# Decoupling the LoRA-delta matmul of the weight quantiser from the rest of a piece's loads: separate adapter loads, a larger step credit, an earlier matmul and an even spread of the vector steps

A Trainium2 kernel in raw Bass, reviewed for correctness before it was run.

## The reference

~~~python
import numpy as np
import jax
import jax.numpy as jnp
def _softmax(x, axis=-1):
    return jax.nn.softmax(x, axis=axis)
def _gelu(x):
    return jax.nn.gelu(x, approximate=True)
def _silu(x):
    return jax.nn.silu(x)
def _sigmoid(x):
    return jax.nn.sigmoid(x)
def _layernorm(x, axis=-1, eps=1e-05):
    m = jnp.mean(x, axis=axis, keepdims=True)
    v = jnp.var(x, axis=axis, keepdims=True)
    return (x - m) / jnp.sqrt(v + eps)
def _scatter_add(tgt, idx, src, axis=0):
    return tgt.at[idx].add(src)
def _segment_sum(src, seg, n):
    return jax.ops.segment_sum(src, seg, n)
kernel_name = 'mk_cond_resid_d2_seqx_r4_99b236'
def setup_inputs(seed: int=0):
    np.random.seed(seed)
    _w = jnp.asarray
    def _rec_inputs():
        import jax
        import jax.numpy as jnp
        _rk = jax.random.key(seed)
        x = 7.22e-05 + 1 * jax.random.normal(jax.random.fold_in(_rk, 1), (32, 64, 1024), jnp.float32)
        _lenS = 64 - jax.random.randint(jax.random.fold_in(_rk, 7), (32,), 0, max(1, 64 // 4) + 1, jnp.int32)
        _lenS2 = 64 - jax.random.randint(jax.random.fold_in(_rk, 8), (32,), 0, max(1, 64 // 4) + 1, jnp.int32)
        itok_B_2_6 = jax.random.randint(jax.random.fold_in(_rk, 11), (32,), 2, 7, jnp.int32)
        condB_codebook = -0.0625 + 0.715345 * jax.random.normal(jax.random.fold_in(_rk, 12), (32,), jnp.float32)
        return (x, itok_B_2_6, condB_codebook)
    x, itok_B_2_6, condB_codebook = _rec_inputs()
    def _L0_cond_setup():
        import jax, jax.numpy as jnp
        import numpy as np
        B, N, H, F = (4, 128, 1024, 2752)
        L, R, RANK = (1, 16, 16)
        SCALE = 0.5
        key = jax.random.key(seed)
        ks = jax.random.split(key, 12)
        nrm = lambda k, shape, fan: jax.random.normal(k, shape, jnp.float32) * fan ** (-0.5)
        inp = {'x': jax.random.normal(ks[0], (B, N, H), jnp.float32), 'W_gate': nrm(ks[1], (F, H), H), 'W_up': nrm(ks[2], (F, H), H), 'W_down': nrm(ks[3], (H, F), F), 'A_gate': nrm(ks[4], (L, R, RANK, H), H), 'B_gate': nrm(ks[5], (L, R, F, RANK), RANK), 'A_up': nrm(ks[6], (L, R, RANK, H), H), 'B_up': nrm(ks[7], (L, R, F, RANK), RANK), 'A_down': nrm(ks[8], (L, R, RANK, F), F), 'B_down': nrm(ks[9], (L, R, H, RANK), RANK), 'lora_indices': jax.random.randint(ks[10], (B,), 0, R), 'layer_idx': 0}
        return inp
    _L0_cond_all = _L0_cond_setup()
    _L0_cond_in = {k: v for k, v in _L0_cond_all.items() if k in ('W_gate', 'W_up', 'W_down', 'A_gate', 'B_gate', 'A_up', 'B_up', 'A_down', 'B_down')}
    del _L0_cond_all
    def _L1_cond_setup():
        import jax, jax.numpy as jnp
        import numpy as np
        GROUP = 128
        LORA_ALPHA = 32.0
        LORA_RANK = 64
        key = jax.random.key(seed)
        k1, k2, k3, k4 = jax.random.split(key, 4)
        O, I = (1024, 1024)
        x = jax.random.normal(k1, (4, 512, I), dtype=jnp.float32)
        weight = jax.random.normal(k2, (O, I), dtype=jnp.float32) * 0.02
        wg = weight.reshape(O, I // GROUP, GROUP)
        scale_log = jnp.log(jnp.clip(jnp.max(jnp.abs(wg), axis=2, keepdims=True), 1e-05))
        codebook = jnp.array([-1.0, -0.25, 0.0, 1.0], dtype=jnp.float32)
        lora_A = jax.random.normal(k3, (LORA_RANK, I), dtype=jnp.float32) * 0.02
        lora_B = jax.random.normal(k4, (O, LORA_RANK), dtype=jnp.float32) * 0.02
        return {'x': x, 'weight': weight, 'scale_log': scale_log, 'codebook': codebook, 'lora_A': lora_A, 'lora_B': lora_B}
    _L1_cond_all = _L1_cond_setup()
    _L1_cond_in = {k: v for k, v in _L1_cond_all.items() if k in ('weight', 'scale_log', 'lora_A', 'lora_B')}
    del _L1_cond_all
    return {'x': x, 'itok_B_2_6': itok_B_2_6, 'condB_codebook': condB_codebook, 'L0_cond_W_gate': _L0_cond_in['W_gate'], 'L0_cond_W_up': _L0_cond_in['W_up'], 'L0_cond_W_down': _L0_cond_in['W_down'], 'L0_cond_A_gate': _L0_cond_in['A_gate'], 'L0_cond_B_gate': _L0_cond_in['B_gate'], 'L0_cond_A_up': _L0_cond_in['A_up'], 'L0_cond_B_up': _L0_cond_in['B_up'], 'L0_cond_A_down': _L0_cond_in['A_down'], 'L0_cond_B_down': _L0_cond_in['B_down'], 'L1_cond_weight': _L1_cond_in['weight'], 'L1_cond_scale_log': _L1_cond_in['scale_log'], 'L1_cond_lora_A': _L1_cond_in['lora_A'], 'L1_cond_lora_B': _L1_cond_in['lora_B']}
def reference(x, itok_B_2_6, condB_codebook, L0_cond_W_gate, L0_cond_W_up, L0_cond_W_down, L0_cond_A_gate, L0_cond_B_gate, L0_cond_A_up, L0_cond_B_up, L0_cond_A_down, L0_cond_B_down, L1_cond_weight, L1_cond_scale_log, L1_cond_lora_A, L1_cond_lora_B):
    import jax
    import jax.numpy as jnp
    def _L0_cond_ref(x, W_gate, W_up, W_down, A_gate, B_gate, A_up, B_up, A_down, B_down, lora_indices, layer_idx):
        import jax, jax.numpy as jnp
        import numpy as np
        B, N, H, F = (4, 128, 1024, 2752)
        L, R, RANK = (1, 16, 16)
        SCALE = 0.5
        def lora_add(base, inp, A, B):
            Ab = A[layer_idx][lora_indices]
            Bb = B[layer_idx][lora_indices]
            t = jnp.einsum('bri,bni->bnr', Ab, inp)
            return base + jnp.einsum('bor,bnr->bno', Bb, t) * SCALE
        gate = lora_add(jnp.einsum('bnh,fh->bnf', x, W_gate), x, A_gate, B_gate)
        up = lora_add(jnp.einsum('bnh,fh->bnf', x, W_up), x, A_up, B_up)
        act = jax.nn.silu(gate) * up
        down = lora_add(jnp.einsum('bnf,hf->bnh', act, W_down), act, A_down, B_down)
        return down
    def _L1_cond_ref(x, weight, scale_log, codebook, lora_A, lora_B):
        import jax, jax.numpy as jnp
        import numpy as np
        GROUP = 128
        LORA_ALPHA = 32.0
        LORA_RANK = 64
        O, I = weight.shape
        lora_delta = lora_B @ lora_A * (LORA_ALPHA / LORA_RANK)
        cb = codebook / jnp.clip(jnp.max(jnp.abs(codebook)), 1e-08)
        scale = jnp.exp(scale_log)
        wg = (weight + lora_delta).reshape(O, I // GROUP, GROUP)
        normalized = wg / scale
        thresholds = (cb[:-1] + cb[1:]) * 0.5
        idx = jnp.searchsorted(thresholds, normalized, side='left')
        quantized = cb[idx]
        w = jax.lax.stop_gradient(quantized - normalized) + normalized
        w_q = (w * scale).reshape(O, I)
        w_eff = w_q + lora_delta
        return x @ w_eff.T
    x = x + _L0_cond_ref(x, L0_cond_W_gate, L0_cond_W_up, L0_cond_W_down, L0_cond_A_gate, L0_cond_B_gate, L0_cond_A_up, L0_cond_B_up, L0_cond_A_down, L0_cond_B_down, itok_B_2_6, 0)
    x = x + _L1_cond_ref(x, L1_cond_weight, L1_cond_scale_log, condB_codebook, L1_cond_lora_A, L1_cond_lora_B)
    return x
_drawn_inputs = setup_inputs
def setup_inputs(seed=0):
    import zlib
    import numpy as np
    out = dict(_drawn_inputs(seed))
    spreads = {}
    factors = {}
    for name, (base, spread) in spreads.items():
        noise = np.random.default_rng([zlib.crc32(name.encode()), seed]).standard_normal(out[name].shape)
        drawn = base * np.exp(spread * noise) if base else spread * noise
        out[name] = jnp.asarray(drawn.astype(out[name].dtype))
    for name, factor in factors.items():
        out[name] = (out[name] * factor).astype(out[name].dtype)
    return out
~~~

## The kernel before

This version passed the check below.

Parts that the change does not touch are left out, as marked.

~~~python
import concourse.bass as bass
from concourse import mybir
from contextlib import ExitStack
F32 = mybir.dt.float32
F32R = mybir.dt.float32r
I32 = mybir.dt.int32
U8 = mybir.dt.uint8
ALU = mybir.AluOpType
ACT = mybir.ActivationFunctionType
AX = mybir.AxisListType
P = 128
BATCH, SEQ, H = 32, 64, 1024
F = 2752
RANK, NADAPT = 16, 16
LRANK = 64
NCODE = 32
TG = 512
NG = BATCH * SEQ // TG
BG = TG // SEQ
NPAIR = BG // 2
KT = H // P
NT = F // P
FREST = F - NT * P
FT = NT + 1
FC = 3
HT = H // P
UNIT = KT * P
U_A, U_P = 0, 2
U_M = U_P + 2 * NT
U_AD = U_M + 1
U_D = U_AD + FC
U_FFN = U_D + FC * HT
SLOTS = 4
LN_B = FT + HT
PIECES = [(256 * i, 256) for i in range(5)] + [(1280, 384), (1664, 384)]
QCOLS = sum(w for _, w in PIECES)
QW = max(w for _, w in PIECES)
NQ = len(PIECES) * NG
assert QCOLS * NG == KT * H and U_FFN % SLOTS == 0
NPIECE = len(PIECES)
BUFFERS = 2
MID = NCODE // 2
QSTEPS = 5 + 2 * (NCODE - 1) + 4
HALF = float(0.5)
LOG2E = 1.4426950408889634
LN2_HI, LN2_LO = 0.693359375, -2.12194440e-4
EXP_POLY = [1.9875691500e-4, 1.3981999507e-3, 8.3334519073e-3, 4.1665795894e-2, 1.6666665459e-1,
            5.0000001201e-1]
ROUND = 12582912.0
def build(nc, x_in, idx_in, code_in, w_in, agu_in, bgu_in, ad_in, bd_in, qw_in, slog_in, qa_in, qb_in,
          mask_gu_in, mask_d_in, out):
    ctx = ExitStack()
    with ctx:
        def sb(name, shape, dt=F32):
            return ctx.enter_context(nc.sbuf_tensor(name, shape, dt))
        def sem(name):
            return ctx.enter_context(nc.semaphore(name))
        def dram(name, shape):
            return nc.dram_tensor(name, shape, F32, kind="Internal").ap()
# ... lines 60 to 90 left out
        q_mask = sb("q_mask", [P, 6, QW], U8)
        q_a = sb("q_a", [LRANK, P])
        q_b = sb("q_b", [LRANK, QW])
        code = sb("code", [P, NCODE])
        small = sb("small", [P, NCODE])
# ... lines 96 to 102 left out
        def bank(name):
            return ctx.enter_context(nc.psum_tensor(name, [P, TG], F32))
        gate_ps = [bank("gate_ps0"), bank("gate_ps1")]
        up_ps = [bank("up_ps0"), bank("up_ps1")]
        t_ps = bank("t_ps")
        out_ps = [bank("out_ps0"), bank("out_ps1")]
        q_ps = bank("q_ps")
        code_ps = q_ps[:, QW:QW + NCODE]
        idx_loaded, code_loaded, masks_loaded = sem("idx_loaded"), sem("code_loaded"), sem("masks_loaded")
        slog_loaded, scale_stored = sem("slog_loaded"), sem("scale_stored")
        a_gathered, b_gathered, d_gathered = sem("a_gathered"), sem("b_gathered"), sem("d_gathered")
        w_loaded = [sem("w_loaded0"), sem("w_loaded1")]
        x_loaded = [sem("x_loaded0"), sem("x_loaded1")]
        b_loaded, q_loaded = sem("b_loaded"), sem("q_loaded")
        w_rounded, w_split = sem("w_rounded"), sem("w_split")
        x_rounded, x_split = sem("x_rounded"), sem("x_split")
        b_rounded, b_split = sem("b_rounded"), sem("b_split")
        silu_done, act_rounded = sem("silu_done"), sem("act_rounded")
        prod_done, act_split, evac_done = sem("prod_done"), sem("act_split"), sem("evac_done")
        t_masked_s, t_rounded_s, t_rest_s = sem("t_masked_s"), sem("t_rounded_s"), sem("t_rest_s")
        t_hi_placed, t_lo_placed = sem("t_hi_placed"), sem("t_lo_placed")
        xsum_done = sem("xsum_done")
        x1_stored, x1_free = sem("x1_stored"), sem("x1_free")
        unit_done, x_used, delta_done = sem("unit_done"), sem("x_used"), sem("delta_done")
        q_step, weff_stored, piece_stored = sem("q_step"), sem("weff_stored"), sem("piece_stored")
        setup_step, idx_ready, code_ready, scale_ready = (sem("setup_step"), sem("idx_ready"),
                                                          sem("code_ready"), sem("scale_ready"))
        def loop(engine, end):
            return nc.Fori(0, end, engines=[engine.engine], hint_back_edge=True)
        block = ctx.enter_context(nc.Block())
        @block.sync
        def _(sp):
            def wait(semaphore, value):
                sp.wait_ge(semaphore, value)
                sp.nop(nofuse=True)
            def load_unit(c, half, src):
                if half is not None:
                    wait(w_split, half * 2 + (c - 1))
                sp.dma_start(w_raw[:, c % 2, :], src).then_inc(w_loaded[c % 2], 16)
            def a_gu(g, s):
                return agu_g[bass.ds(g, 1), s, :, :, :, :].rearrange("a p m b n -> (a p) (m b n)")
            def a_d(g, s):
                return ad_g[bass.ds(g, 1), s, :, :, :].rearrange("a p b n -> (a p) (b n)")
            def w_eff(o):
                return weff_d[:, :, o * P:(o + 1) * P]
            def load_x(m, j, src):
                if not isinstance(m, int) or m >= 2:
                    wait(x_split, m - 1)
                sp.dma_start(x_raw[:, j % 2, :], src[:, j, :]).then_inc(x_loaded[j % 2], 16)
            def load_b(n, src, width):
                wait(b_split, n + 1)
                for c in range(3):
                    sp.dma_start(b_raw[32 * c:32 * c + 32, :, 0:width], src).then_inc(b_loaded, 16)
            def adapter(g, b):
                return bass.ds(sp.value_load(idx[0:1, bass.ds(g * BG + b, 1)], min_val=0, max_val=NADAPT - 1), 1)
            def gather_a(g, s, b, one):
                sp.dma_start(agu_g[bass.ds(g, 1), bass.ds(s, 1), :, :, b, :].rearrange("a s p m n -> (a s p) m n"),
                             agu_in[one, :, :, :].rearrange("a p m n -> (a p) m n")).then_inc(a_gathered, 16)
            def gather_b(g, s, b, one):
                rows, pair = slice(b % 2 * RANK, b % 2 * RANK + RANK), bass.ds(s * 2 + b // 2, 1)
                sp.dma_start(bgu_g[bass.ds(g, 1), :, rows, pair, :].rearrange("a t k c n -> (a t) (k c) n"),
                             bgu_in[one, :, :, :].rearrange("a t k n -> (a t) k n")).then_inc(b_gathered, 16)
            def gather_d(g, s, b, one):
                rows, pair = slice(b % 2 * RANK, b % 2 * RANK + RANK), bass.ds(s * 2 + b // 2, 1)
                sp.dma_start(ad_g[bass.ds(g, 1), :, :, bass.ds(s * 4 + b, 1), :].rearrange("a t p b n -> (a t) p (b n)"),
                             ad_in[one, :, :, :].rearrange("a t p n -> (a t) p n")).then_inc(d_gathered, 16)
# ... lines 169 to 171 left out
            for j in range(2):
                load_x(j, j, x_in[0, :, :, :])
            wait(idx_ready, 1)
            for b in range(BG):
                gather_a(0, b // 4, b % 4, adapter(0, b))
            for b in range(BG):
                gather_b(0, b // 4, b % 4, adapter(0, b))
            wait(a_gathered, 16 * BG)
            for s in range(2):
                load_unit(U_A + s, None, a_gu(0, s))
# ... lines 182 to 191 left out
            def ffn(g, last):
                half = g * (U_FFN // 2)
                def before(c):
# ... lines 195 to 200 left out
                    if 50 <= c <= 71 and (c - 50) % 3 == 0:
                        j = (c - 50) // 3
                        if last:
                            if j == 0:
                                wait(x1_stored, 16 * HT)
                            load_x((g + 1) * KT + j, j, x1_d[0, :, :, :])
                        else:
# ... lines 208 to 222 left out
                unit(4)
                wait(b_gathered, (g + 1) * (16 * BG))
                unit(5)
                wait(d_gathered, (g + 1) * (2 * 16 * BG))
                with loop(sp, 2) as i:
                    for k in range(16):
                        if k % 4 == 2 and not last:
                            one = adapter(g + 1, i * 4 + k // 4)
                            gather_a(g + 1, i, k // 4, one)
                            gather_b(g + 1, i, k // 4, one)
                            gather_d(g + 1, i, k // 4, one)
                        if k % 2 == 1:
                            q = i * 8 + (k + 1) // 2
                            load_b(g * LN_B + q,
                                   bgu_g[bass.ds(g, 1), bass.ds(q, 1), :, :, :].rearrange("a t r c n -> (a t r) c n"), 2 * P)
                        load_unit(6 + k, half + i * 8,
                                  w_in[bass.ds(i * 16 + (6 + k - U_P), 1), :, :].rearrange("a p n -> (a p) n"))
                for c in range(38, U_FFN):
                    unit(c)
                if not last:
                    wait(a_gathered, (g + 2) * (16 * BG))
                for c in range(U_FFN, U_FFN + SLOTS):
                    if last:
                        wait_w_eff(c - U_FFN)
                    unit(c)
            def wait_w_eff(o):
                after = sum(at % H >= (o + 1) * P for at, _ in PIECES[-2:])
                wait(weff_stored, 16 * (NQ - after))
            def second(g, last):
                half = NG * (U_FFN // 2) + g * (HT // 2)
                m = (NG + 1) * KT + g * KT
                if not last:
                    wait(x1_stored, (g + 2) * (16 * HT))
                    src = x1_d[bass.ds(g + 1, 1), :, :, :].rearrange("a p k n -> (a p) k n")
                    load_x(m, 0, src)
                    load_x(m + 1, 1, src)
                for c in range(SLOTS, HT):
                    wait_w_eff(c)
                    load_unit(c, half, w_eff(c))
                if not last:
                    for c in range(SLOTS):
                        load_unit(HT + c, half, w_eff(c))
                    for j in range(2, KT):
                        load_x(m + j, j, src)
            with loop(sp, NG - 1) as g:
                ffn(g, False)
            ffn(NG - 1, True)
            with loop(sp, NG - 1) as g:
                second(g, False)
            second(NG - 1, True)
        @block.gpsimd
        def _(pool):
            def wait(semaphore, value):
                pool.wait_ge(semaphore, value)
                pool.nop(nofuse=True)
            pool.sem_inc(x1_free, BUFFERS)
            pool.sem_inc(piece_stored, 1)
            pool.dma_start(code[:, :], code_in[0:1, :].to_broadcast([P, NCODE])).then_inc(code_loaded, 16)
            pool.dma_start(q_scale[:, 0:KT * H // P], slog_in).then_inc(slog_loaded, 16)
            pool.dma_start(mask_gu[:, :], mask_gu_in).then_inc(masks_loaded, 16)
            pool.dma_start(mask_d[:, :], mask_d_in).then_inc(masks_loaded, 16)
            wait(scale_ready, 1)
            pool.dma_start(scale_d[0, :, :], q_scale[:, 0:KT * H // P]).then_inc(scale_stored, 16)
            pool.dma_start(scale_d[1, :, :], q_recip[:, 0:KT * H // P]).then_inc(scale_stored, 16)
            wait(scale_stored, 32)
            scale_row = scale_d.rearrange("a p n -> a (p n)")
            weff_flat = weff_d.rearrange("p k n -> p (k n)")
            def load_piece(g, i):
                at, width = PIECES[i]
                pos = bass.ds(g * QCOLS + at, width)
                pool.dma_start(q_a[:, :], qa_in[:, bass.ds(g * 8 + at // 256, 1), :].rearrange("r a n -> r (a n)")).then_inc(q_loaded, 16)
                pool.dma_start(q_b[:, 0:width], qb_in[:, at:at + width]).then_inc(q_loaded, 16)
                pool.dma_start(q_w[:, 0:width], qw_in[:, pos]).then_inc(q_loaded, 16)
                for r, buffer in ((1, q_recip), (0, q_scale)):
                    pool.dma_start(buffer[:, 0:width], scale_row[r:r + 1, pos].to_broadcast([P, width])).then_inc(q_loaded, 16)
            def store_x1(n, j, dst):
                wait(evac_done, n + 1 + BUFFERS)
                pool.dma_start(dst, x1[:, j % 2, :]).then_inc(x1_stored, 16)
                wait(x1_stored, n * 16 + 16)
                pool.sem_inc(x1_free, 1)
            def piece(g, last, i):
                n, (at, width) = g * NPIECE + i, PIECES[i]
                wait(q_step, n * QSTEPS + (QSTEPS + 1))
                if i + 1 < NPIECE:
                    load_piece(g, i + 1)
                elif not last:
                    load_piece(g + 1, 0)
                pool.dma_start(weff_flat[:, bass.ds(g * QCOLS + at, width)], q_acc[:, 0:width]).then_inc(weff_stored, 16)
                wait(weff_stored, n * 16 + 16)
                pool.sem_inc(piece_stored, 1)
            def ffn(g, last):
                for i in range(5):
                    piece(g, last, i)
                for j in range(HT):
                    store_x1(g * HT + j, j, x1_d[bass.ds(g, 1), :, j, :].rearrange("a p n -> (a p) n"))
                    if j % 4 == 3:
                        piece(g, last, 5 + j // 4)
            def second(g):
                for o in range(HT):
                    store_x1(NG * HT + g * HT + o, o, out[bass.ds(g, 1), o, :, :].rearrange("a p n -> (a p) n"))
            load_piece(0, 0)
            with loop(pool, NG - 1) as g:
                ffn(g, False)
            ffn(NG - 1, True)
            with loop(pool, NG) as g:
                second(g)
            wait(x1_stored, 16 * 2 * NG * HT)
        @block.scalar
        def _(act):
# ... lines 332 to 336 left out
            def round_x(m, j, half, evac):
                act.wait_ge(x_loaded[j % 2], 16 * (half + (j // 2 + 1)))
                if evac:
                    act.wait_ge(evac_done, m - KT + 1 + BUFFERS)
                return copy(x_hi[:, j:j + 1, :] if isinstance(j, int) else x_hi[:, j, :], x_raw[:, j % 2:j % 2 + 1, :])
            def round_b(n, width):
                act.wait_ge(b_loaded, n * 48 + 48)
                copy(b_stack[:, :, 0:width], b_raw[:, :, 0:width]).then_inc(b_rounded, 1)
            def place_t(n, half_rows, dst):
                act.wait_ge(t_masked_s, n + 1)
# ... lines 347 to 375 left out
            def ffn(g):
# ... lines 377 to 413 left out
                with loop(act, 2) as it:
                    for k in range(12):
# ... lines 416 to 418 left out
                        if k % 3 == 2:
                            j = it * 4 + k // 3
                            act.wait_ge(x_loaded[(k // 3) % 2], 16 * ((g + 1) * 4 + it * 2 + (k // 3 // 2 + 1)))
                            act.wait_ge(evac_done, g * HT + j + (1 + BUFFERS))
                            copy(x_hi[:, bass.ds(j, 1), :], x_raw[:, (k // 3) % 2:(k // 3) % 2 + 1, :]).then_inc(x_rounded, 1)
                        round_unit(52 + k, half + it * 6)
            def second(g, last):
                base, half = NG * U_FFN + g * HT, NG * (U_FFN // 2) + g * (HT // 2)
                m = (NG + 1) * KT + g * KT
                for v in range(HT):
                    if v == HT - 1 and not last:
                        for k in range(KT - 1):
                            act.wait_ge(x_used, g * (KT - 1) + (k + 1))
                            round_x(m + k, k, (NG + 1) * 4 + g * 4, True).then_inc(x_rounded, 1)
                    act.wait_ge(unit_done, base + (v + 1))
                    if v == HT - 1 and not last:
                        round_x(m + v, v, (NG + 1) * 4 + g * 4, True).then_inc(x_rounded, 1)
                    if v < HT - SLOTS or not last:
                        round_unit(SLOTS + v, half)
            with loop(act, NG) as g:
                ffn(g)
            with loop(act, NG - 1) as g:
                second(g, False)
            second(NG - 1, True)
        @block.vector
        def _(dve):
            def step(n, ins):
                ins.then_inc(setup_step, 1)
                dve.wait_ge(setup_step, n)
            for credited in (prod_done, act_split, evac_done):
                dve.sem_inc(credited, BUFFERS)
            dve.sem_inc(b_split, 1)
            dve.sem_inc(q_step, 1)
            dve.wait_ge(idx_loaded, 16)
            n = 0
            chain = []
            fa, fb = idx_f[:, 0, :], idx_f[:, 1, :]
            chain.append(lambda: nc.vector.tensor_copy(fa, idx_raw[:, :]))
            chain.append(lambda: nc.vector.tensor_scalar(fb, fa, 0.0, float(NADAPT), ALU.is_lt, ALU.mult))
            chain.append(lambda: nc.vector.tensor_tensor(fa, fa, fb, ALU.add))
            chain.append(lambda: nc.vector.tensor_scalar(fb, fa, 0.0, float(NADAPT - 1), ALU.max, ALU.min))
            for n, make in enumerate(chain):
                step(n + 1, make())
            nc.vector.tensor_copy(idx[:, :], fb).then_inc(idx_ready, 1)
            def split_unit(c, u):
                dve.wait_ge(w_rounded, u + 1)
                nc.vector.tensor_tensor(w_lo[:, c % SLOTS, :], w_raw[:, c % 2, :], f32(w_hi[:, c % SLOTS, :]),
                                        ALU.subtract).then_inc(w_split, 1)
            def split_x(m, j, at):
                dve.wait_ge(x_rounded, m + 1)
                nc.vector.tensor_tensor(x_lo[:, at, :], x_raw[:, j % 2:j % 2 + 1, :], f32(x_hi[:, at, :]),
                                        ALU.subtract).then_inc(x_split, 1)
            def split_b(n, width):
                rows = slice(2 * RANK, 4 * RANK)
                dve.wait_ge(b_rounded, n + 1)
                nc.vector.tensor_tensor(b_stack[rows, :, 0:width], b_raw[rows, :, 0:width],
                                        f32(b_stack[rows, :, 0:width]), ALU.subtract).then_inc(b_split, 1)
            for j in range(2):
                split_x(j, j, slice(j, j + 1))
# ... lines 478 to 511 left out
            STT = nc.vector.scalar_tensor_tensor
# ... lines 513 to 538 left out
            step(n + 1, nc.vector.tensor_tensor(sx, sp_, s2, ALU.mult))
            nc.vector.reciprocal(q_recip[:, 0:w], sx).then_inc(scale_ready, 1)
            def piece_steps(n, width):
                delta, w, acc = q_delta[:, 0:width], q_w[:, 0:width], q_acc[:, 0:width]
                steps = []
                def add(make, after=None, before=None):
                    at = len(steps)
                    need = at if after is None else after
                    def run():
                        if before:
                            before()
                        if need > 0:
                            dve.wait_ge(q_step, n * QSTEPS + (need + 1))
                        make().then_inc(q_step, 1)
                    steps.append(run)
                def inputs():
                    dve.wait_ge(q_loaded, n * 80 + 80)
                    dve.wait_ge(delta_done, n + 1)
                add(lambda: nc.vector.tensor_scalar(delta, q_ps[:, 0:width], HALF, None, ALU.mult), before=inputs)
                add(lambda: nc.vector.tensor_tensor(w, w, delta, ALU.add))
                add(lambda: nc.vector.tensor_tensor(w, w, q_recip[:, 0:width], ALU.mult))
                add(lambda: nc.vector.tensor_copy(q_acc2[:, 0:width], code[:, MID:MID + 1].to_broadcast([P, width])),
                    after=0)
                add(lambda: nc.vector.tensor_copy(acc, code[:, 0:1].to_broadcast([P, width])), after=0,
                    before=lambda: dve.wait_ge(piece_stored, n + 1))
                chains = ((acc, 0), (q_acc2[:, 0:width], MID))
                def above(chain, i, after):
                    first = chains[chain][1]
                    add(lambda: nc.vector.tensor_scalar(q_mask[:, 2 * (i % 3) + chain, 0:width], w,
                                                        thr[:, first + i + 1:first + i + 2], None, ALU.is_gt), after=after)
                def take(chain, i, before=None):
                    target, first = chains[chain]
                    code_of = code_ps[:, first + i + 1:first + i + 2]
                    add(lambda: nc.vector.copy_predicated(target, q_mask[:, 2 * (i % 3) + chain, 0:width],
                                                          code_of.to_broadcast([P, width])), after=0, before=before)
                def settle():
                    at = len(steps)
                    def run():
                        dve.wait_ge(q_step, n * QSTEPS + (at + 1))
                        dve.nop(nofuse=True)
                    return run
                above(0, 0, len(steps))
                above(1, 0, 0)
                for i in range(MID - 1):
                    if i + 1 < MID - 1:
                        above(0, i + 1, 0)
                        above(1, i + 1, len(steps) - 1)
                        take(0, i)
                    else:
                        take(0, i, settle())
                    take(1, i)
                add(lambda: nc.vector.tensor_scalar(q_mask[:, 2 * ((MID - 1) % 3), 0:width], w,
                                                    thr[:, MID:MID + 1], None, ALU.is_gt))
                add(lambda: nc.vector.copy_predicated(acc, q_mask[:, 2 * ((MID - 1) % 3), 0:width],
                                                      q_acc2[:, 0:width]), after=0, before=settle())
                add(lambda: nc.vector.tensor_tensor(acc, acc, w, ALU.subtract))
                add(lambda: nc.vector.tensor_tensor(acc, acc, w, ALU.add))
                add(lambda: nc.vector.tensor_tensor(acc, acc, q_scale[:, 0:width], ALU.mult))
                add(lambda: nc.vector.tensor_tensor(acc, acc, delta, ALU.add))
                assert len(steps) == QSTEPS
                return steps
            def share(steps, k, of):
                for run in steps[QSTEPS * k // of:QSTEPS * (k + 1) // of]:
                    run()
            def place_t(n, mask, src, dst, pairs):
# ... lines 604 to 615 left out
            LO = slice(4 * RANK, 6 * RANK)
# ... lines 617 to 624 left out
            def product(q, k):
                dve.wait_ge(silu_done, q + 1)
                nc.vector.tensor_tensor(gated[:, k % 2, :], gated[:, k % 2, :], up_ps[k % 2][:, :],
                                        ALU.mult).then_inc(prod_done, 1)
            def split_act(q, k, at):
                dve.wait_ge(act_rounded, q + 1)
                nc.vector.tensor_tensor(act_lo[:, at, :], gated[:, k % 2:k % 2 + 1, :], f32(act_hi[:, at, :]),
                                        ALU.subtract).then_inc(act_split, 1)
            def residual(n, j, at):
                dve.wait_ge(x1_free, n + 1)
                nc.vector.tensor_tensor(x1[:, j % 2:j % 2 + 1, :], f32(x_hi[:, at, :]), f32(x_lo[:, at, :]),
                                        ALU.add).then_inc(xsum_done, 1)
            def evacuate(n, j):
# ... lines 638 to 641 left out
            def ffn(g):
# ... lines 643 to 649 left out
                place_gu(g)
                split_unit(5, base + 5)
                with loop(dve, 5) as i:
                    steps = piece_steps(g * NPIECE + i, 256)
                    for k in range(8):
                        dve.wait_ge(unit_done, base + i * 8 + (3 + k))
                        if k % 2 == 1:
                            q = i * 4 + k // 2
                            product(g * FT + q, k // 2)
                            split_b(g * LN_B + q + 1, 2 * P)
                            split_act(g * FT + q, k // 2, bass.ds(q, 1))
                        split_unit(6 + k, base + i * 8 + (6 + k))
                        if k >= 1:
                            share(steps, k - 1, 7)
                done(42)
                split_unit(46, base + 46)
                done(43)
                product(g * FT + 20, 0)
                split_b(g * LN_B + 21, 2 * P)
                split_act(g * FT + 20, 0, slice(20, 21))
                split_unit(47, base + 47)
                done(44)
                dve.wait_ge(silu_done, g * FT + 22)
                nc.vector.tensor_tensor(gated[0:FREST, 1, :], gated[FREST:P, 1, :], gate_ps[1][FREST:P, :],
                                        ALU.mult).then_inc(prod_done, 1)
                dve.wait_ge(act_rounded, g * FT + 22)
# ... lines 676 to 684 left out
                with loop(dve, 2) as it:
                    steps = piece_steps(g * NPIECE + it + 5, PIECES[5][1])
                    for k in range(12):
                        j = it * 4 + k // 3
                        if k % 3 == 2:
                            residual(g * HT + j, k // 3, bass.ds(j, 1))
                        dve.wait_ge(unit_done, base + it * 12 + (U_D + 1 + k))
                        if k % 3 == 0:
                            split_b(g * LN_B + FT + j, P)
                        if k % 3 == 2:
                            evacuate(g * HT + j, k // 3)
                            split_x((g + 1) * KT + j, k // 3, bass.ds(j, 1))
                        split_unit(52 + k, base + it * 12 + (52 + k))
                        if k >= 2:
                            share(steps, k - 2, 10)
            def second(g, last):
                base = NG * U_FFN + g * HT
                m = (NG + 1) * KT + g * KT
                for v in range(HT):
                    n = NG * HT + g * HT + v
                    if v == HT - 1 and not last:
                        for k in range(KT - 1):
                            split_x(m + k, k, slice(k, k + 1))
                    residual(n, v, slice(v, v + 1))
                    dve.wait_ge(unit_done, base + (v + 1))
                    evacuate(n, v)
                    if v == HT - 1 and not last:
                        split_x(m + v, v, slice(v, v + 1))
                    if v < HT - SLOTS or not last:
                        split_unit(SLOTS + v, base + SLOTS + v)
            with loop(dve, NG) as g:
# ... lines 716 to 720 left out
        def _(pe):
            mm = nc.tensor.matmul
            def three(out_ap, w_hi_ap, w_lo_ap, m_hi, m_lo, start, stop=False):
                mm(out_ap, w_hi_ap, m_hi, start=start, stop=False)
                mm(out_ap, w_hi_ap, m_lo, start=False, stop=False)
                return mm(out_ap, w_lo_ap, m_hi, start=False, stop=stop)
            def unit(slot, out_ap, moving, start=True, stop=False, tiles=KT, wait=None, mark=None):
                for k in range(tiles):
                    if wait:
                        wait(k)
                    m_hi, m_lo = moving(k)
                    n = m_hi.shape[0]
                    cols = slice(k * P, (k + 1) * P)
                    last = three(out_ap, w_hi[0:n, slot, cols], w_lo[0:n, slot, cols], m_hi, m_lo,
                                 start and k == 0, stop and k == tiles - 1)
                    if mark:
                        mark(k, last)
                return last
            def x_moving(k):
                return x_hi[:, k, :], x_lo[:, k, :]
            def lora(out_tile, b_ap, t_ap, stop=True):
                for pair in range(NPAIR):
                    last = mm(out_tile[:, pair * P:(pair + 1) * P], b_ap[:, pair, :], t_ap[:, pair, :],
                              start=False, stop=stop and pair == NPAIR - 1)
                return last
            def delta(n, width):
                pe.wait_ge(q_loaded, n * 80 + 80)
                mm(q_ps[:, 0:width], q_a[:, :], q_b[:, 0:width], start=True, stop=True).then_inc(delta_done, 1)
            def pair(base, c, q, k, n_b, first=None):
                pe.wait_ge(w_split, base + c + 1)
                pe.wait_ge(prod_done, q + 1)
                unit(c % SLOTS, gate_ps[k % 2][:, :], x_moving)
                pe.wait_ge(b_split, n_b + 2)
                if first is not None:
                    pe.wait_ge(t_hi_placed, 2 * first + 1)
                    pe.wait_ge(t_lo_placed, 2 * first + 1)
                lora(gate_ps[k % 2], b_stack[:, :, 0:P], t_gu[:, 0, :, :]).then_inc(unit_done, 1)
            def pair_up(base, c, k):
                pe.wait_ge(w_split, base + c + 1)
                unit(c % SLOTS, up_ps[k % 2][:, :], x_moving)
                lora(up_ps[k % 2], b_stack[:, :, P:2 * P], t_gu[:, 1, :, :]).then_inc(unit_done, 1)
            def ffn(g):
                base = g * U_FFN
                for s in range(2):
                    pe.wait_ge(w_split, base + s + 1)
                    cols = slice(s * TG // 2, (s + 1) * TG // 2)
                    for k in range(KT):
                        if s == 0:
                            pe.wait_ge(x_split, g * KT + (k + 1))
                        last = three(t_ps[:, cols], w_hi[:, s, k::KT], w_lo[:, s, k::KT], x_hi[:, k, cols],
                                     x_lo[:, k, cols], k == 0, k == KT - 1)
                    last.then_inc(unit_done, 1)
                with loop(pe, 5) as i:
                    for k in range(8):
                        if k == 2:
                            delta(g * NPIECE + i, 256)
                        if k % 2 == 0:
                            pair(base + i * 8, 2 + k, g * FT + i * 4 + k // 2, k // 2, g * LN_B + i * 4 + k // 2,
                                 g if k == 0 else None)
                        else:
                            pair_up(base + i * 8, 2 + k, k // 2)
                pair(base, 42, g * FT + 20, 0, g * LN_B + 20)
                pair_up(base, 43, 0)
                pe.wait_ge(w_split, base + U_M + 1)
                pe.wait_ge(prod_done, g * FT + NT + 1)
                unit(U_M % SLOTS, gate_ps[1][:, :], x_moving)
                pe.wait_ge(b_split, g * LN_B + FT + 1)
                lora(gate_ps[1], b_stack[:, :, 0:P], t_gu[:, 0, :, :], stop=False)
                lora(gate_ps[1], b_stack[:, :, P:2 * P], t_gu[:, 1, :, :]).then_inc(unit_done, 1)
                def act_moving(t):
                    rows = FREST if t == NT else P
                    return act_hi[0:rows, t, :], act_lo[0:rows, t, :]
                for s in range(FC):
                    c = U_AD + s
                    pe.wait_ge(w_split, base + c + 1)
                    for k in range(min(KT, FT - s * KT)):
                        t = s * KT + k
                        m_hi, m_lo = act_moving(t)
                        n = m_hi.shape[0]
                        pe.wait_ge(act_split, g * FT + (t + 1 + BUFFERS))
                        last = three(t_ps[:, :], w_hi[0:n, c % SLOTS, k::KT], w_lo[0:n, c % SLOTS, k::KT], m_hi, m_lo,
                                     t == 0, t == FT - 1)
                    last.then_inc(unit_done, 1)
                with loop(pe, 2) as it:
                    for k in range(12):
# ... lines 806 to 808 left out
                        n = g * HT + it * 4 + jj
                        pe.wait_ge(w_split, base + it * 12 + (c + 1))
                        if s == 0:
                            pe.wait_ge(evac_done, n + 1)
                        last = unit(c % SLOTS, out_ps[jj % 2][:, :], lambda k: act_moving(s * KT + k), start=s == 0,
                                    tiles=min(KT, FT - s * KT))
                        if s == 2:
                            if k == 2:
                                pe.wait_ge(t_hi_placed, 2 * g + 2)
                                pe.wait_ge(t_lo_placed, 2 * g + 2)
                            pe.wait_ge(b_split, g * LN_B + it * 4 + (FT + jj + 2))
                            last = lora(out_ps[jj % 2], b_stack[:, :, 0:P], t_d[:, :, :])
                        last.then_inc(unit_done, 1)
                        if k == 3:
                            delta(g * NPIECE + it + 5, PIECES[5][1])
            def second(g):
                base = NG * U_FFN + g * HT
                for o in range(HT):
                    pe.wait_ge(w_split, base + o + 1)
                    pe.wait_ge(evac_done, g * HT + (NG * HT + o + 1))
                    def wait(k):
                        pe.wait_ge(x_split, NG * KT + g * KT + (k + 1))
                    def mark(k, last):
                        if k < KT - 1:
                            last.then_inc(x_used, 1)
                    unit(o % SLOTS, out_ps[o % 2][:, :], x_moving, stop=True, wait=wait if o == 0 else None,
                         mark=mark if o == HT - 1 else None).then_inc(unit_done, 1)
            with loop(pe, NG) as g:
                ffn(g)
            with loop(pe, NG) as g:
                second(g)
def kernel(**inputs):
# ... lines 841 to 854 left out
    FP = FC * KT * P
# ... lines 856 to 890 left out
    aps = {n: nc.dram_tensor(n, a.shape, mybir.dt.from_np(a.dtype), kind="ExternalInput").ap()
           for n, a in arrays.items()}
    out = nc.dram_tensor("out", [NG, HT, P, TG], F32, kind="ExternalOutput").ap()
# ... lines 894 to 897 left out
~~~

## The change

The quantised second-layer weight is built in 28 pieces of 71 vector steps each, hidden under the FFN matmuls. The change gives the adapter operands `q_a` and `q_b` their own semaphore, `q_ab_loaded`, so that they can be fetched as soon as the previous delta matmul has consumed them. The delta for the next piece can then run once the first vector step has copied the previous delta out of `q_ps`. With the delta ready earlier, the vector steps are spread over all 8 or 12 slots of a loop trip instead of 7 or 10. `q_step` is credited with a whole piece so that the tensor engine can wait on a point inside the previous piece.

~~~diff
--- before.py
+++ after.py
@@ -112,9 +112,9 @@
         slog_loaded, scale_stored = sem("slog_loaded"), sem("scale_stored")
         a_gathered, b_gathered, d_gathered = sem("a_gathered"), sem("b_gathered"), sem("d_gathered")
         w_loaded = [sem("w_loaded0"), sem("w_loaded1")]
         x_loaded = [sem("x_loaded0"), sem("x_loaded1")]
-        b_loaded, q_loaded = sem("b_loaded"), sem("q_loaded")
+        b_loaded, q_loaded, q_ab_loaded = sem("b_loaded"), sem("q_loaded"), sem("q_ab_loaded")
         w_rounded, w_split = sem("w_rounded"), sem("w_split")
         x_rounded, x_split = sem("x_rounded"), sem("x_split")
         b_rounded, b_split = sem("b_rounded"), sem("b_split")
         silu_done, act_rounded = sem("silu_done"), sem("act_rounded")
@@ -274,10 +274,15 @@
         def _(pool):
             def wait(semaphore, value):
                 pool.wait_ge(semaphore, value)
                 pool.nop(nofuse=True)
+            def load_adapter(g, i):
+                at, width = PIECES[i]
+                pool.dma_start(q_a[:, :], qa_in[:, bass.ds(g * 8 + at // 256, 1), :].rearrange("r a n -> r (a n)")).then_inc(q_ab_loaded, 16)
+                pool.dma_start(q_b[:, 0:width], qb_in[:, at:at + width]).then_inc(q_ab_loaded, 16)
             pool.sem_inc(x1_free, BUFFERS)
             pool.sem_inc(piece_stored, 1)
+            load_adapter(0, 0)
             pool.dma_start(code[:, :], code_in[0:1, :].to_broadcast([P, NCODE])).then_inc(code_loaded, 16)
             pool.dma_start(q_scale[:, 0:KT * H // P], slog_in).then_inc(slog_loaded, 16)
             pool.dma_start(mask_gu[:, :], mask_gu_in).then_inc(masks_loaded, 16)
             pool.dma_start(mask_d[:, :], mask_d_in).then_inc(masks_loaded, 16)
@@ -289,10 +294,8 @@
             weff_flat = weff_d.rearrange("p k n -> p (k n)")
             def load_piece(g, i):
                 at, width = PIECES[i]
                 pos = bass.ds(g * QCOLS + at, width)
-                pool.dma_start(q_a[:, :], qa_in[:, bass.ds(g * 8 + at // 256, 1), :].rearrange("r a n -> r (a n)")).then_inc(q_loaded, 16)
-                pool.dma_start(q_b[:, 0:width], qb_in[:, at:at + width]).then_inc(q_loaded, 16)
                 pool.dma_start(q_w[:, 0:width], qw_in[:, pos]).then_inc(q_loaded, 16)
                 for r, buffer in ((1, q_recip), (0, q_scale)):
                     pool.dma_start(buffer[:, 0:width], scale_row[r:r + 1, pos].to_broadcast([P, width])).then_inc(q_loaded, 16)
             def store_x1(n, j, dst):
@@ -301,13 +304,15 @@
                 wait(x1_stored, n * 16 + 16)
                 pool.sem_inc(x1_free, 1)
             def piece(g, last, i):
                 n, (at, width) = g * NPIECE + i, PIECES[i]
-                wait(q_step, n * QSTEPS + (QSTEPS + 1))
-                if i + 1 < NPIECE:
-                    load_piece(g, i + 1)
-                elif not last:
-                    load_piece(g + 1, 0)
+                more, after = i + 1 < NPIECE or not last, (g, i + 1) if i + 1 < NPIECE else (g + 1, 0)
+                if more:
+                    wait(delta_done, n + 1)
+                    load_adapter(*after)
+                wait(q_step, n * QSTEPS + 2 * QSTEPS)
+                if more:
+                    load_piece(*after)
                 pool.dma_start(weff_flat[:, bass.ds(g * QCOLS + at, width)], q_acc[:, 0:width]).then_inc(weff_stored, 16)
                 wait(weff_stored, n * 16 + 16)
                 pool.sem_inc(piece_stored, 1)
             def ffn(g, last):
@@ -447,9 +452,9 @@
                 dve.wait_ge(setup_step, n)
             for credited in (prod_done, act_split, evac_done):
                 dve.sem_inc(credited, BUFFERS)
             dve.sem_inc(b_split, 1)
-            dve.sem_inc(q_step, 1)
+            dve.sem_inc(q_step, QSTEPS)
             dve.wait_ge(idx_loaded, 16)
             n = 0
             chain = []
             fa, fb = idx_f[:, 0, :], idx_f[:, 1, :]
@@ -547,13 +552,13 @@
                     def run():
                         if before:
                             before()
                         if need > 0:
-                            dve.wait_ge(q_step, n * QSTEPS + (need + 1))
+                            dve.wait_ge(q_step, n * QSTEPS + (need + QSTEPS))
                         make().then_inc(q_step, 1)
                     steps.append(run)
                 def inputs():
-                    dve.wait_ge(q_loaded, n * 80 + 80)
+                    dve.wait_ge(q_loaded, n * 48 + 48)
                     dve.wait_ge(delta_done, n + 1)
                 add(lambda: nc.vector.tensor_scalar(delta, q_ps[:, 0:width], HALF, None, ALU.mult), before=inputs)
                 add(lambda: nc.vector.tensor_tensor(w, w, delta, ALU.add))
                 add(lambda: nc.vector.tensor_tensor(w, w, q_recip[:, 0:width], ALU.mult))
@@ -573,9 +578,9 @@
                                                           code_of.to_broadcast([P, width])), after=0, before=before)
                 def settle():
                     at = len(steps)
                     def run():
-                        dve.wait_ge(q_step, n * QSTEPS + (at + 1))
+                        dve.wait_ge(q_step, n * QSTEPS + (at + QSTEPS))
                         dve.nop(nofuse=True)
                     return run
                 above(0, 0, len(steps))
                 above(1, 0, 0)
@@ -658,10 +663,9 @@
                             product(g * FT + q, k // 2)
                             split_b(g * LN_B + q + 1, 2 * P)
                             split_act(g * FT + q, k // 2, bass.ds(q, 1))
                         split_unit(6 + k, base + i * 8 + (6 + k))
-                        if k >= 1:
-                            share(steps, k - 1, 7)
+                        share(steps, k, 8)
                 done(42)
                 split_unit(46, base + 46)
                 done(43)
                 product(g * FT + 20, 0)
@@ -694,10 +698,9 @@
                         if k % 3 == 2:
                             evacuate(g * HT + j, k // 3)
                             split_x((g + 1) * KT + j, k // 3, bass.ds(j, 1))
                         split_unit(52 + k, base + it * 12 + (52 + k))
-                        if k >= 2:
-                            share(steps, k - 2, 10)
+                        share(steps, k, 12)
             def second(g, last):
                 base = NG * U_FFN + g * HT
                 m = (NG + 1) * KT + g * KT
                 for v in range(HT):
@@ -743,9 +746,10 @@
                     last = mm(out_tile[:, pair * P:(pair + 1) * P], b_ap[:, pair, :], t_ap[:, pair, :],
                               start=False, stop=stop and pair == NPAIR - 1)
                 return last
             def delta(n, width):
-                pe.wait_ge(q_loaded, n * 80 + 80)
+                pe.wait_ge(q_ab_loaded, n * 32 + 32)
+                pe.wait_ge(q_step, n * QSTEPS + 1)
                 mm(q_ps[:, 0:width], q_a[:, :], q_b[:, 0:width], start=True, stop=True).then_inc(delta_done, 1)
             def pair(base, c, q, k, n_b, first=None):
                 pe.wait_ge(w_split, base + c + 1)
                 pe.wait_ge(prod_done, q + 1)
@@ -771,9 +775,9 @@
                                      x_lo[:, k, cols], k == 0, k == KT - 1)
                     last.then_inc(unit_done, 1)
                 with loop(pe, 5) as i:
                     for k in range(8):
-                        if k == 2:
+                        if k == 1:
                             delta(g * NPIECE + i, 256)
                         if k % 2 == 0:
                             pair(base + i * 8, 2 + k, g * FT + i * 4 + k // 2, k // 2, g * LN_B + i * 4 + k // 2,
                                  g if k == 0 else None)
@@ -818,9 +822,9 @@
                                 pe.wait_ge(t_lo_placed, 2 * g + 2)
                             pe.wait_ge(b_split, g * LN_B + it * 4 + (FT + jj + 2))
                             last = lora(out_ps[jj % 2], b_stack[:, :, 0:P], t_d[:, :, :])
                         last.then_inc(unit_done, 1)
-                        if k == 3:
+                        if k == 1:
                             delta(g * NPIECE + it + 5, PIECES[5][1])
             def second(g):
                 base = NG * U_FFN + g * HT
                 for o in range(HT):
~~~

## The check

The check is the build for the chip, then a run in the instruction-level simulator with its race detector on. The run must end, and the outputs must be finite and agree with the reference within bounds. The ways it can end:

A. it passes
B. a data race: two accesses to the same memory (SBUF, PSUM or DRAM) that nothing orders, a PSUM bank conflict among them
C. a semaphore race: a wait that different increments can meet, or an increment or clear that is not ordered with a wait and can change what the wait sees
D. deadlock or hang: instructions wait on each other for ever, whether the build finds the cycle, the simulator stops, or the run times out
E. NaN or inf turns up in an output or on the way
F. wrong values: finite, but they differ from the reference by more than the check allows
G. a read of memory that was never written or still holds another tile's data, or an access out of bounds
H. the build refuses the kernel: no space, an operand or instruction that the hardware rules do not allow, or a check of the builder such as low-precision accumulation
I. the chip stops the program with an error

## The review, before the run

**PSUM bank `q_ps` (highest risk).** The bank has two tenants. `delta` writes columns 0:256 or 0:384. `code_ps = q_ps[:, QW:QW + NCODE]` occupies columns 384:416 of the same 2 KiB bank, on the same partitions. Every `take` reads `code_ps` through `copy_predicated`.

Step numbers in a piece:
- Step 0 evacuates the delta.
- Steps 3 and 4 seed the accumulators.
- Steps 5 to 64 are masks and takes; the last takes are steps 62, 63 and 64.
- Steps 65 to 70 finish the piece.

Before the change, `delta(n)` waited for `q_loaded` at `n * 80 + 80`. Pool issued those loads only after all 71 steps of piece n-1, so no take could meet the matmul.

Now `delta(n)` waits for `q_ab_loaded` and `pe.wait_ge(q_step, n * QSTEPS + 1)`. With a credit of 71, that value means only step 0 of piece n-1 has finished. This protects columns 0:width, but not the bank while the takes read it. `load_adapter(n)` is issued after `delta(n-1)`, so `q_ab_loaded` adds no order with the takes either.

Other waits might order them by accident. In the five-trip loop, `share(steps, 7, 8)` runs steps 62..70 at k=7 of trip i-1, after `split_b`, `split_act` and `split_unit`. Before `delta` at k=1 of trip i, PE runs only `pair` k=0, whose waits, besides `t_hi_placed` and `t_lo_placed` from ahead of the loop, are:
- `w_split` for unit 2+8i, produced at vector k=4 of trip i-1.
- `prod_done`, whose two credits reach back to k=5.
- `b_split`, produced at k=7 but ahead of the share.

None of these follows steps 62, 63 and 64. The wait for unit 3+8i comes after `delta`.

The two-trip loop has the same hole. At it=1, `delta` follows unit 61, whose split is made at vector k=9. Share 10 of trip 0 runs steps 59..64, which hold takes.

Disjoint columns do not help. The Trainium skill's PSUM page says that two engines on one bank and quadrant collide even at disjoint columns, and that the guard must be by bank. A wait of `n * QSTEPS + 65` would have covered the takes.

**Bank at other boundaries.** Safe. For i=0, `t_hi_placed` and `t_lo_placed` follow vector work that comes after the previous group's pieces. For it=0, the split of unit 49 follows the five-trip loop.

**`q_step` counts.** The credit is 71. Step waits use `need + QSTEPS`, `settle` uses `at + QSTEPS`, and pool waits for `n * QSTEPS + 2 * QSTEPS`. All agree. Only the vector engine increments it.

**`q_a` and `q_b` reuse.** Safe. Pool does `wait(delta_done, n + 1)` before `load_adapter`. Two DMAs give 32 per piece, matching `n * 32 + 32`. The next pair cannot start early, so a mixed count cannot satisfy a wait.

**`q_loaded`.** Three DMAs give 48, matching `n * 48 + 48`. The loads still follow the end of the previous piece, so `q_w`, `q_recip` and `q_scale` are not overwritten in use.

**Deadlock.** At k=0 the vector engine blocks in step 0 for `delta(n)`. PE reaches it after unit 2+8i, or after unit 49 or 61, whose splits are already done. Pool issued `load_adapter(n)` in `piece(n-1)`. For n=6 of a group, that load waits for `store_x1` of j=3, which needs unit 59, already complete. Beyond work already complete by then, `piece_stored` needs only DMAs. No cycle.

**Shares.** `share(steps, k, 8)` and `share(steps, k, 12)` cover all 71 steps.

**Shapes, initial loads and numerics.** `load_adapter(0, 0)` writes untouched buffers. Slices and arithmetic are as before. Clearing written-bits over the bank does not disturb the data in `code_ps`.

**Least trust:** `pe.wait_ge(q_step, n * QSTEPS + 1)` in `delta`, against the reads of `code_ps` in `take`. It would pass only if the detector compares byte ranges alone.

A 25%, B 67%, C 2%, D 3%, E 0%, F 1%, G 1%, H 1%, I 0%

Forecast: B.

## The result

The version failed with a data race.

~~~text
PsumBankConflict: PSUM bank conflict (core 0): PE WRITE(q_ps) and the earlier DVE READ(q_ps) both use PSUM bank 7, partitions 0-31, and nothing orders them: the earlier instruction is DVE instruction #156 and engine PE is only synchronized with DVE instructions through #153. Two engines may not access one 2048-byte PSUM bank within the same 32-partition quadrant at the same time, reads included and whether or not their bytes overlap (here partitions 0-127 on DVE and 0-127 on PE): the bank is one single-ported RAM per partition and the hardware does not arbitrate. On trn2 the NEFF runs to completion and NRT reports TRAINIUM_NC_ERROR_TYPE_PSUM_COLLISION (NRT_EXEC_COMPLETED_WITH_ERR, code 1004), a colliding read can return corrupted data and a colliding Activation or DVE write is mostly dropped; measured for every pairing of a PE write, an Activation read or write and a DVE read or write in one block, clean across quadrants and across banks. Order the two with a semaphore wait, or put them on different banks. (neuron-cc's scheduler fences such pairs, in a pass concourse does not run; Tile serializes the accesses to each PSUM bank.)
Prior Instruction I-4082 : DVE CopyPredicated out=[dt.float32@q_acc2_set:[[384, 128], [1, 256]]] in=[dt.uint8@q_mask_set+1152:[[2304, 128], [1, 256]], dt.float32@q_ps_set+414:[[512, 128], [0, 256]]]  update:S[q_step]++1
Current Instruction I-4905 :  PE Matmult wait:S[q_step]>=R[PE_tmp_4902] out=[dt.float32@q_ps_set:[[512, 128], [1, 256]]] in=[dt.float32@q_b_set:[[384, 64], [1, 256]], dt.float32@q_a_set:[[128, 64], [1, 128]]] start_tensor_calc=True stop_tensor_calc=True tile_size=(64, 128) tile_position=(0, 0)  update:S[delta_done]++1
~~~

## The repair

A later version passed the same check. Against the failing version:

~~~diff
--- before.py
+++ after.py
@@ -100,20 +100,19 @@
         idx = sb("idx", [1, BATCH], I32)
         def f32(ap):
             return ap.bitcast(F32)
         def bank(name):
             return ctx.enter_context(nc.psum_tensor(name, [P, TG], F32))
         gate_ps = [bank("gate_ps0"), bank("gate_ps1")]
         up_ps = [bank("up_ps0"), bank("up_ps1")]
         t_ps = bank("t_ps")
         out_ps = [bank("out_ps0"), bank("out_ps1")]
-        q_ps = bank("q_ps")
-        code_ps = q_ps[:, QW:QW + NCODE]
+        code_ps = bank("code_ps")[:, 0:NCODE]
         idx_loaded, code_loaded, masks_loaded = sem("idx_loaded"), sem("code_loaded"), sem("masks_loaded")
         slog_loaded, scale_stored = sem("slog_loaded"), sem("scale_stored")
         a_gathered, b_gathered, d_gathered = sem("a_gathered"), sem("b_gathered"), sem("d_gathered")
         w_loaded = [sem("w_loaded0"), sem("w_loaded1")]
         x_loaded = [sem("x_loaded0"), sem("x_loaded1")]
         b_loaded, q_loaded, q_ab_loaded = sem("b_loaded"), sem("q_loaded"), sem("q_ab_loaded")
         w_rounded, w_split = sem("w_rounded"), sem("w_split")
         x_rounded, x_split = sem("x_rounded"), sem("x_split")
         b_rounded, b_split = sem("b_rounded"), sem("b_split")
@@ -553,19 +552,19 @@
                         if before:
                             before()
                         if need > 0:
                             dve.wait_ge(q_step, n * QSTEPS + (need + QSTEPS))
                         make().then_inc(q_step, 1)
                     steps.append(run)
                 def inputs():
                     dve.wait_ge(q_loaded, n * 48 + 48)
                     dve.wait_ge(delta_done, n + 1)
-                add(lambda: nc.vector.tensor_scalar(delta, q_ps[:, 0:width], HALF, None, ALU.mult), before=inputs)
+                add(lambda: nc.vector.tensor_scalar(delta, t_ps[:, 0:width], HALF, None, ALU.mult), before=inputs)
                 add(lambda: nc.vector.tensor_tensor(w, w, delta, ALU.add))
                 add(lambda: nc.vector.tensor_tensor(w, w, q_recip[:, 0:width], ALU.mult))
                 add(lambda: nc.vector.tensor_copy(q_acc2[:, 0:width], code[:, MID:MID + 1].to_broadcast([P, width])),
                     after=0)
                 add(lambda: nc.vector.tensor_copy(acc, code[:, 0:1].to_broadcast([P, width])), after=0,
                     before=lambda: dve.wait_ge(piece_stored, n + 1))
                 chains = ((acc, 0), (q_acc2[:, 0:width], MID))
                 def above(chain, i, after):
                     first = chains[chain][1]
@@ -740,22 +739,23 @@
                         mark(k, last)
                 return last
             def x_moving(k):
                 return x_hi[:, k, :], x_lo[:, k, :]
             def lora(out_tile, b_ap, t_ap, stop=True):
                 for pair in range(NPAIR):
                     last = mm(out_tile[:, pair * P:(pair + 1) * P], b_ap[:, pair, :], t_ap[:, pair, :],
                               start=False, stop=stop and pair == NPAIR - 1)
                 return last
-            def delta(n, width):
+            def delta(n, width, read):
+                pe.wait_ge(t_masked_s, read)
                 pe.wait_ge(q_ab_loaded, n * 32 + 32)
                 pe.wait_ge(q_step, n * QSTEPS + 1)
-                mm(q_ps[:, 0:width], q_a[:, :], q_b[:, 0:width], start=True, stop=True).then_inc(delta_done, 1)
+                mm(t_ps[:, 0:width], q_a[:, :], q_b[:, 0:width], start=True, stop=True).then_inc(delta_done, 1)
             def pair(base, c, q, k, n_b, first=None):
                 pe.wait_ge(w_split, base + c + 1)
                 pe.wait_ge(prod_done, q + 1)
                 unit(c % SLOTS, gate_ps[k % 2][:, :], x_moving)
                 pe.wait_ge(b_split, n_b + 2)
                 if first is not None:
                     pe.wait_ge(t_hi_placed, 2 * first + 1)
                     pe.wait_ge(t_lo_placed, 2 * first + 1)
                 lora(gate_ps[k % 2], b_stack[:, :, 0:P], t_gu[:, 0, :, :]).then_inc(unit_done, 1)
@@ -771,19 +771,19 @@
                     for k in range(KT):
                         if s == 0:
                             pe.wait_ge(x_split, g * KT + (k + 1))
                         last = three(t_ps[:, cols], w_hi[:, s, k::KT], w_lo[:, s, k::KT], x_hi[:, k, cols],
                                      x_lo[:, k, cols], k == 0, k == KT - 1)
                     last.then_inc(unit_done, 1)
                 with loop(pe, 5) as i:
                     for k in range(8):
                         if k == 1:
-                            delta(g * NPIECE + i, 256)
+                            delta(g * NPIECE + i, 256, 2 * g + 1)
                         if k % 2 == 0:
                             pair(base + i * 8, 2 + k, g * FT + i * 4 + k // 2, k // 2, g * LN_B + i * 4 + k // 2,
                                  g if k == 0 else None)
                         else:
                             pair_up(base + i * 8, 2 + k, k // 2)
                 pair(base, 42, g * FT + 20, 0, g * LN_B + 20)
                 pair_up(base, 43, 0)
                 pe.wait_ge(w_split, base + U_M + 1)
                 pe.wait_ge(prod_done, g * FT + NT + 1)
@@ -818,19 +818,19 @@
                                     tiles=min(KT, FT - s * KT))
                         if s == 2:
                             if k == 2:
                                 pe.wait_ge(t_hi_placed, 2 * g + 2)
                                 pe.wait_ge(t_lo_placed, 2 * g + 2)
                             pe.wait_ge(b_split, g * LN_B + it * 4 + (FT + jj + 2))
                             last = lora(out_ps[jj % 2], b_stack[:, :, 0:P], t_d[:, :, :])
                         last.then_inc(unit_done, 1)
                         if k == 1:
-                            delta(g * NPIECE + it + 5, PIECES[5][1])
+                            delta(g * NPIECE + it + 5, PIECES[5][1], 2 * g + 2)
             def second(g):
                 base = NG * U_FFN + g * HT
                 for o in range(HT):
                     pe.wait_ge(w_split, base + o + 1)
                     pe.wait_ge(evac_done, g * HT + (NG * HT + o + 1))
                     def wait(k):
                         pe.wait_ge(x_split, NG * KT + g * KT + (k + 1))
                     def mark(k, last):
                         if k < KT - 1:
~~~

## Which parts matter

Each of these was run through the same check:

- only the part of the repair at lines 562 to 562 (from `add(lambda: nc.vector.tensor_scalar(delta, q_ps[:, 0:width], HALF, Non`) of the failing version: failed with a data race, as before
- the repair without its part at lines 109 to 110 (from `q_ps = bank("q_ps")`) of the failing version: passed the check

## Why

**The fault.** `code_ps = q_ps[:, QW:QW + NCODE]` puts the code table in columns 384 to 415 of the PSUM bank that `delta` writes with `mm(q_ps[:, 0:width], ...)`. Every `take` reads that table on the vector engine.

Before the change, `delta(n)` waited for `q_loaded`, and those loads were issued only after all 71 steps of piece n-1. Now it waits for `q_ab_loaded`, whose loads within the five-trip loop follow `delta(n-1)` but not the takes of piece n-1, and for `pe.wait_ge(q_step, n * QSTEPS + 1)`. With a credit of 71, that value is reached when step 0 of piece n-1 is done: 71 + 71(n-1) + 1. Step 0 is the only reader of the delta columns, but takes go on reading the bank up to step 64.

**The message, counted out.**
- The read is at `q_ps_set+414`. 414 - 384 = 30 = 16 + i + 1, so i = 13 in the chain that starts at `MID`.
- The mask offset 1152 = 3 × 384 is slot 2 × (13 % 3) + 1 = 3, which agrees.
- Steps 5 and 6 are the first masks, and each i up to 13 takes four steps from step 7. `take(1, 13)` is therefore step 62.
- `share(steps, 7, 8)` starts at 71 × 7 // 8 = 62, so step 62 opens the share at k = 7.
- The matmul is 256 wide, so it is the `delta` of the five-trip loop.

Of PE's waits before that `delta`, the latest to be met in vector order is `pe.wait_ge(b_split, n_b + 2)` in `pair`. It is met by the `split_b` at k = 7 of the previous trip. After that `split_b` come `split_act`, `split_unit` and step 62. If only such instructions are numbered, they are #153, #154, #155 and #156, as the message has it. By the same count a trip of the five-trip loop issues 91 of them and step 62 is the 83rd, so #156 lies in the first trip, although the setup lines are partly left out.

**The repair.** It moves the delta into `t_ps`: the matmul becomes `mm(t_ps[:, 0:width], ...)`, and step 0 reads `t_ps[:, 0:width]`. PE then no longer writes the codes' bank during the pieces. The retained `q_step` wait now covers the previous piece's use of the delta's bank, because step 0 is the only piece step that reads it. This cures the fault rather than silencing the check: the two accesses are on different banks.

Sharing `t_ps` brings its own ordering. `pe.wait_ge(t_masked_s, read)` keeps the delta behind the masking of the adapter product. In the other direction, unit 45 (`U_AD`) is split at k = 7 of the fifth trip, after step 0 of that trip. Unit 72, the next group's first, is split at k = 8 of the second `it` trip, again after step 0. So the next adapter matmuls follow the delta's read.

**What the runs of parts decide.** Changing only step 0's source still failed with a data race: `delta` went on writing `q_ps`. The repair without the lines that rename the bank passed, so `bank("code_ps")[:, 0:NCODE]` is tidying; with the delta gone, `q_ps` holds only codes. The working part is therefore among the source of step 0, the matmul's target and the `t_masked_s` wait with its arguments.

The separate adapter loads, the credit of 71 and the even shares stay in the passing version and are not faulty in themselves.

**Not settled.** No run removes the `t_masked_s` wait alone, and the body of `place_t` is left out. By count the two-trip loop does not have the hole, although share 10 of 12 covers steps 59 to 64 while unit 61, ahead of the second trip's `delta`, is split at k = 9. That `delta` waits for adapter loads that pool issues in the group's piece 5, after `store_x1` of j = 3 has waited for `evac_done`. The vector engine evacuates j = 3 at k = 11 of the first trip, after those takes (the body of `evacuate` is left out). Waiting for `n * QSTEPS + 65` in the old bank should also order the pair (not run).

## On a chip

Yes, if the two accesses overlap in time: the Trainium skill's PSUM page reports that a TensorE write and a VectorE read on one bank and quadrant raise `PSUM_COLLISION` (status 1004) and that colliding reads mostly return wrong data, even at disjoint columns. Here the damaged reads would be code values that `copy_predicated` puts into `q_acc` or `q_acc2`, and so into the stored weights. How often the two would meet on hardware is not shown.

## The review in hindsight

The forecast and the cause were both right. The deciding step was to read `pe.wait_ge(q_step, n * QSTEPS + 1)` as an instruction number, "only step 0 of piece n-1 has finished", and then to list what still reads the bank after step 0.

The second useful step was to test whether other waits close the gap by accident. The review placed `b_split` "at k=7 but ahead of the share" and the share at "steps 62..70". The tool's pair is exactly that: the take at step 62, with PE synchronized to a point three vector instructions earlier.

The review also noted that disjoint columns give no protection, which is what kept the correct byte-range guard from looking sufficient. Its list of safe places (`q_step` counts, `q_a` and `q_b` reuse, `q_loaded`, shares) is consistent with the passing version, which keeps all of them. One step does not hold by count: the review gave the two-trip loop the same hole, but there the adapter loads for the second trip wait, through `store_x1` of j = 3, for an evacuation that follows the takes. Its suggested wait at 65 was not run; the repair moved the delta to another bank instead.

## What to carry to other kernels

When a wait is weakened so that a matmul can start earlier, list every access to the whole PSUM bank that the old wait covered, not only the columns the matmul overwrites. Per the Trainium skill's PSUM page, the guard has to be by bank and quadrant. Turn each semaphore value into the step it stands for, and compare it with the last step that touches the bank. If long-lived data shares a bank with a matmul target, moving the target to a bank whose readers finish early can remove the conflict, provided the new bank's own readers and writers are ordered too.
